# A change to a kernel

A Trainium2 kernel in raw Bass for eight cores. Each change is traced through the code before it is run; then its result is given, and at the end why.

## The inputs

From the reference program:

~~~python
kernel_name = 'mk_seq_preln_d1_jaxref_1024_644334'
def setup_inputs(seed: int = 0):
    np.random.seed(seed)
    _w = jnp.asarray
    def _L0_attn_setup():
        import jax, jax.numpy as jnp
        import numpy as np
        B, S, D = (4, 4096, 1024)
        key = jax.random.key(seed)
        ks = jax.random.split(key, 7)
        scale = 1.0 / np.sqrt(D)
        return {'x': jax.random.normal(ks[0], (B, S, D), dtype=jnp.float32), 'Wk': jax.random.normal(ks[1], (D, D), dtype=jnp.float32) * scale, 'bk': jax.random.normal(ks[2], (D,), dtype=jnp.float32) * scale, 'Wv': jax.random.normal(ks[3], (D, D), dtype=jnp.float32) * scale, 'bv': jax.random.normal(ks[4], (D,), dtype=jnp.float32) * scale, 'Wq': jax.random.normal(ks[5], (D, D), dtype=jnp.float32) * scale, 'bq': jax.random.normal(ks[6], (D,), dtype=jnp.float32) * scale}
    _L0_attn_in = _L0_attn_setup()
    def _L0_ffn_setup():
        import jax, jax.numpy as jnp
        import numpy as np
        MODEL_DIM = 1024
        HIDDEN = 2048
        NUM_GROUPS = 2
        EXPERTS_PER_GP = 4
        NUM_EXPERTS = NUM_GROUPS * EXPERTS_PER_GP
        TOP_K = 2
        B, T = (2, 2048)
        def _swiglu(x):
            a, b = jnp.split(x, 2, axis=-1)
            return jax.nn.silu(a) * b
        key = jax.random.key(seed)
        ks = jax.random.split(key, 7)
        s = 0.02
        return {'x': jax.random.normal(ks[0], (B, T, MODEL_DIM), jnp.float32), 'w_in': jax.random.normal(ks[1], (HIDDEN * 2, MODEL_DIM), jnp.float32) * s, 'w_out': jax.random.normal(ks[2], (MODEL_DIM, HIDDEN), jnp.float32) * s, 'w1': jax.random.normal(ks[3], (HIDDEN * 2, MODEL_DIM), jnp.float32) * s, 'w2': jax.random.normal(ks[4], (NUM_EXPERTS, MODEL_DIM, HIDDEN), jnp.float32) * s, 'wg': jax.random.normal(ks[5], (NUM_GROUPS, MODEL_DIM), jnp.float32) * s, 'we': jax.random.normal(ks[6], (NUM_EXPERTS, MODEL_DIM), jnp.float32) * s, 'gb': jnp.zeros((NUM_GROUPS,), jnp.float32), 'eb': jnp.zeros((NUM_EXPERTS,), jnp.float32)}
    _L0_ffn_in = _L0_ffn_setup()
    _d = {
        "L0_attn_x": _L0_attn_in["x"],
        "L0_attn_Wk": _L0_attn_in["Wk"],
        "L0_attn_bk": _L0_attn_in["bk"],
        "L0_attn_Wv": _L0_attn_in["Wv"],
        "L0_attn_bv": _L0_attn_in["bv"],
        "L0_attn_Wq": _L0_attn_in["Wq"],
        "L0_attn_bq": _L0_attn_in["bq"],
        "L0_ffn_w_in": _L0_ffn_in["w_in"],
        "L0_ffn_w_out": _L0_ffn_in["w_out"],
        "L0_ffn_w1": _L0_ffn_in["w1"],
        "L0_ffn_w2": _L0_ffn_in["w2"],
        "L0_ffn_wg": _L0_ffn_in["wg"],
        "L0_ffn_we": _L0_ffn_in["we"],
        "L0_ffn_gb": _L0_ffn_in["gb"],
        "L0_ffn_eb": _L0_ffn_in["eb"],
    }
    _x0 = _d["L0_attn_x"]
    _d["L0_attn_x"] = jax.random.normal(jax.random.fold_in(jax.random.key(seed), 1), (4, 8192, 1024), dtype=_x0.dtype)
    del _x0
    return _d
~~~

## The kernel

This version passes the check below. Parts that the changes do not touch are left out, as marked.

~~~python
import math
from collections import deque
from contextlib import ExitStack
import numpy as np
import ml_dtypes
import concourse.bass as bass
import concourse.mybir as mybir
from concourse.bass_utils import run_bass_kernel_spmd
F32 = mybir.dt.float32
BF16 = mybir.dt.bfloat16
I32 = mybir.dt.int32
ALU = mybir.AluOpType
ACTF = mybir.ActivationFunctionType
AX = mybir.AxisListType
BF = ml_dtypes.bfloat16
D = 1024
HID = 2048
NE = 8
NCORES = 8
BIG = 1e30
SB0 = 16640
C0 = 1.0 / 32.0
CLASSES = ((0, 1), (0, 2), (0, 3), (1, 3), (1, 2), (2, 3),
           (4, 5), (4, 6), (4, 7), (5, 7), (5, 6), (6, 7))
def _chunkmaj(a, p=128):
    R, C = a.shape
    return np.ascontiguousarray(
        a.reshape(R // p, p, C).transpose(1, 0, 2).reshape(p, (R // p) * C)
    )
def _make_consts():
    N = D
    j = np.arange(512, dtype=np.float64)
    f = np.concatenate([np.arange(0, 512, 2), np.arange(1, 512, 2)]).astype(np.float64)
    ang = 2.0 * np.pi * np.outer(j, f) / N
    cosm = np.cos(ang)
    sinm = np.sin(ang)
    alt = np.where(np.arange(N) % 2 == 0, 1.0, -1.0)
    ft = np.zeros((512, N), dtype=np.float64)
    ft[:, 0:256] = cosm[:, 0:256]
    ft[:, 256:512] = -sinm[:, 0:256]
    ft[:, 256] = alt[0:512]
    ft[:, 512:768] = cosm[:, 256:512]
    ft[:, 768:1024] = -sinm[:, 256:512]
    n_ = np.arange(512, dtype=np.float64)
    angn = 2.0 * np.pi * np.outer(f, n_) / N
    g = np.zeros((N, 512), dtype=np.float64)
    c = 1.0 / (N * math.sqrt(D))
    g[0, :] = c
    g[1:512, :] = math.sqrt(2.0) * np.cos(angn[1:512, :]) * c
    g[512, :] = alt[0:512] * c
    g[513:1024, :] = -math.sqrt(2.0) * np.sin(angn[1:512, :]) * c
    return {
        "ft": _chunkmaj(ft.astype(np.float32).astype(BF)),
        "gmat": _chunkmaj(g.astype(np.float32).astype(BF)),
        "ident": np.eye(128, dtype=np.float32),
        "ltri": np.triu(np.ones((128, 128), dtype=np.float32)),
    }
def _pieces_16(w):
    a = w.reshape(16, 128, 8, 128)
    return np.ascontiguousarray(a.transpose(0, 3, 2, 1).reshape(16, 128, 1024))
def build_nc(T=4096, TP=4096):
    assert T == 4096 and TP == 4096
    NT = T // 128
    NPT = TP // 128
    nc = bass.Bass("TRN2", target_bir_lowering=False)
    x_d = nc.dram_tensor("x", [T, D], F32, kind="ExternalInput")
    xp_d = nc.dram_tensor("xp", [TP, D], F32, kind="ExternalInput")
    mask_d = nc.dram_tensor("mask", [128, 1], F32, kind="ExternalInput")
    wk_d = nc.dram_tensor("Wk", [128, 8 * D], F32, kind="ExternalInput")
    wv_d = nc.dram_tensor("Wv", [128, 8 * D], F32, kind="ExternalInput")
    wq_d = nc.dram_tensor("Wq", [128, 8 * D], F32, kind="ExternalInput")
    bk_d = nc.dram_tensor("bk", [128, 8], F32, kind="ExternalInput")
    bv_d = nc.dram_tensor("bv", [128, 8], F32, kind="ExternalInput")
    bq_d = nc.dram_tensor("bq", [128, 8], F32, kind="ExternalInput")
    ft_d = nc.dram_tensor("ft", [128, 4 * D], BF16, kind="ExternalInput")
    gm_d = nc.dram_tensor("gmat", [128, 8 * 512], BF16, kind="ExternalInput")
    id_d = nc.dram_tensor("ident", [128, 128], F32, kind="ExternalInput")
    lt_d = nc.dram_tensor("ltri", [128, 128], F32, kind="ExternalInput")
    wia_d = nc.dram_tensor("w_inT_a", [16, 128, D], F32, kind="ExternalInput")
    wib_d = nc.dram_tensor("w_inT_b", [16, 128, D], F32, kind="ExternalInput")
    w1a_d = nc.dram_tensor("w1T_a", [16, 128, D], F32, kind="ExternalInput")
    w1b_d = nc.dram_tensor("w1T_b", [16, 128, D], F32, kind="ExternalInput")
    wo_d = nc.dram_tensor("w_outT", [128, 16 * D], F32, kind="ExternalInput")
    w2_d = nc.dram_tensor("w2T", [NE, 128, 16 * D], F32, kind="ExternalInput")
    wg_d = nc.dram_tensor("wgT", [128, 80], F32, kind="ExternalInput")
    gb_d = nc.dram_tensor("gbeb", [128, 10], F32, kind="ExternalInput")
    out_d = nc.dram_tensor("out", [T, D], F32, kind="ExternalOutput")
    x1s_d = nc.dram_tensor("x1s", [T, D], F32)
    hi_d = nc.dram_tensor("hi_s", [T, D], BF16)
    hs_d = nc.dram_tensor("hs_s", [NT, 128, 16, 128], BF16)
    y0_d = nc.dram_tensor("y0_s", [T, D], F32)
    rec_d = nc.dram_tensor("rec_s", [T, 16], F32)
    PE, DVE, ACT, SP, PL = nc.tensor, nc.vector, nc.scalar, nc.sync, nc.gpsimd
    with ExitStack() as glob:
        sem = lambda name: glob.enter_context(nc.semaphore(name))
        def at(name, kb, shape, dt):
            return nc.alloc_sbuf_tensor_at(name, shape, dt, offset=SB0 + int(kb * 1024))
        cofs = [204 * 1024]
        def cst(name, shape, dt):
            n = shape[1] * (2 if dt == BF16 else 4)
            o = cofs[0]
            cofs[0] += (n + 31) // 32 * 32
            assert SB0 + cofs[0] <= 229368
            return nc.alloc_sbuf_tensor_at(name, shape, dt, offset=SB0 + o)
        id_b = cst("id_b", [128, 128], BF16)
        lt_b = cst("lt_b", [128, 128], BF16)
        one_b = cst("one_b", [128, 128], BF16)
        e127 = cst("e127", [128, 128], BF16)
        mask_f = cst("mask_f", [128, 1], F32)
        bcol = cst("bcol", [128, 24], F32)
        bsd = cst("bsd", [128, 24], F32)
        wsum = cst("wsum", [128, 24], F32)
        vsd = cst("vsd", [128, 24], F32)
        m2c = cst("m2c", [128, 4], F32)
        negc = cst("negc", [128, 1], F32)
        posc = cst("posc", [128, 1], F32)
        eps_c = cst("eps_c", [128, 1], F32)
        wg_b = cst("wg_b", [128, 80], BF16)
        gbb = cst("gbb", [128, 10], F32)
        stats = cst("stats", [128, 12], F32)
        aggr = cst("aggr", [128, 8], F32)
        rcol = cst("rcol", [128, 8], F32)
        nrm = cst("nrm", [128, 4], F32)
        qsc = cst("qsc", [128, 4], F32)
        st2 = cst("st2", [128, 12], F32)
        ag2 = cst("ag2", [128, 4], F32)
        rc2 = cst("rc2", [128, 4], F32)
        fl = cst("fl", [128, 8], I32)
        code = cst("code", [128, 4 * NT], I32)
        pos_i = cst("pos_i", [128, NT], I32)
        tok_i = cst("tok_i", [128, NT], I32)
        P = [glob.enter_context(nc.psum_tensor(f"P{i}", [128, D], F32)) for i in range(4)]
        hiT = at("hiT", 0, [128, 8 * T], BF16)
        hiT3 = hiT.ap().rearrange("p (dc n) -> p dc n", dc=8)
        s_cst = sem("s_cst")
        s_ini = sem("s_ini")
        CST = 128
        DVE.memset(one_b[:, :], 1.0)
        DVE.memset(eps_c[:, :], 1e-5)
        DVE.memset(negc[:, :], -C0)
        DVE.memset(posc[:, :], C0)
        DVE.drain()
        DVE.engine_nop().then_inc(s_ini, 1)
        ACT.wait_ge(s_ini, 1)
        PE.wait_ge(s_ini, 1)
        s_ft = sem("s_ft")
        s_gm = sem("s_gm")
        s_w = [sem(f"s_w{i}") for i in range(3)]
        sv_ge = sem("sv_ge")
        sc_w = sem("sc_w")
        sv_w = sem("sv_w")
        st_mt = sem("st_mt")
        sv_mt = sem("sv_mt")
        st_o = sem("st_o")
        sc_cc = sem("sc_cc")
        sx = [sem(f"sx{i}") for i in range(6)]
        cnt_sp = {0: 0, 1: 0, 2: 0, 3: 0}
        ld_need = {}
        ss = [sem(f"ss{i}") for i in range(2)]
        st_f = sem("st_f")
        sc_f = sem("sc_f")
        sv_td = sem("sv_td")
        sv_st = sem("sv_st")
        sc_ln = sem("sc_ln")
        sv_ln = sem("sv_ln")
        st_xT = sem("st_xT")
        sc_xT = sem("sc_xT")
        st_k = sem("st_k")
        st_v = sem("st_v")
        st_q = sem("st_q")
        sc_k = sem("sc_k")
        sc_v = sem("sc_v")
        sc_cq = sem("sc_cq")
        sv_kv = sem("sv_kv")
        sv_cr = sem("sv_cr")
        st_m = sem("st_m")
        sc_m = sem("sc_m")
        sv_m = sem("sv_m")
        st_cm = sem("st_cm")
        sv_q1 = sem("sv_q1")
        sc_nm = sem("sc_nm")
        sv_sc = sem("sv_sc")
        sc_ap = sem("sc_ap")
        st_qT = sem("st_qT")
        sc_qT = sem("sc_qT")
        st_id = sem("st_id")
        sv_x1 = sem("sv_x1")
        sv_l2 = sem("sv_l2")
        sc_l2 = sem("sc_l2")
        sv_hi = sem("sv_hi")
        st_hT = sem("st_hT")
        sc_hT = sem("sc_hT")
        s_hst = [sem(f"s_hst{i}") for i in range(2)]
        with ExitStack() as stA:
            wtk_b = at("wtk_b", 64, [128, 8 * D], BF16)
            wtv_b = at("wtv_b", 80, [128, 8 * D], BF16)
            wtq_b = at("wtq_b", 96, [128, 8 * D], BF16)
            ps_tr, ps_kv, ps_q, ps_id = P
            psA16 = ps_tr[:, 0:512].bitcast(BF16)
            psB16 = ps_tr[:, 512:1024].bitcast(BF16)
            xf = at("xf", 144, [128, 4 * D], F32)
            xln_b = at("xln_b", 160, [128, 2 * D], BF16)
            xT_b = at("xT_b", 164, [128, 2 * D], BF16)
            cqs_b = at("cqs_b", 142, [128, D], BF16)
            with ExitStack() as stF:
                ftb = at("ftb", 112, [128, 4 * D], BF16)
                wch = at("wch", 120, [128, 6 * D], F32)
                wc_b = [at(f"wc{i}_b", 160 + 16 * i, [128, 8 * D], BF16) for i in range(2)]
                m_sb = at("m_sb", 176, [128, 8 * D], BF16)
                hh = at("hh", 168, [128, 2 * 4 * 512], BF16)
                junk = at("junk", 192, [128, 2 * D], BF16)
                zero_b = at("zero_b", 200, [128, 512], BF16)
# ... lines 213 to 218 left out
                def wsrc(p, k):
                    return wch[:, (p % 3 * 2 + k) * D:(p % 3 * 2 + k + 1) * D]
                def w_load(p):
                    if p >= 3:
                        PL.wait_ge(sv_w, p - 2)
                    w, jp = divmod(p, 4)
                    for k in range(2):
                        c = jp + 4 * k
                        PL.dma_start(wsrc(p, k), w_ds[w].ap()[:, c * D:(c + 1) * D]
                                     ).then_inc(s_w[p % 3], 16)
                def w_sum(p):
                    ACT.wait_ge(s_w[p % 3], 32 * (p // 3 + 1))
                    for k in range(2):
                        ai = ACT.activation(junk[:, k * D:(k + 1) * D], wsrc(p, k), ACTF.Identity, scale=-1.0 / D,
                                            accum_out=wsum[:, 2 * p + k:2 * p + k + 1])
                    ACT.drain()
                    ACT.nop().then_inc(sc_w, 1)
# ... lines 236 to 273 left out
                def fold_evac(g, ps):
                    w, dc = divmod(g, 8)
                    ACT.wait_ge(st_f, g + 1)
                    dst = wts[w][:, dc * D:(dc + 1) * D].rearrange("p (r e k) -> p e r k", r=2, e=2)
                    src = ps.ap().rearrange("p (e r k) -> p e r k", r=2, e=2)
                    ACT.activation(dst, src, ACTF.Identity,
                                   scale=math.sqrt(2.0) if w == 0 else 1.0).then_inc(sc_f, 1)
# ... lines 281 to 295 left out
                GTOT = NPT + NT
# ... lines 297 to 300 left out
                def xsrc(g):
                    return xf[:, (g % 4) * D:(g % 4 + 1) * D]
                def sp_load(g):
                    if g >= 4:
                        SP.wait_ge(*(done[g - 4] if g - 4 < NPT else (sv_td, g - 3 - NPT)))
                    ap = xp_t[g] if g < NPT else x_t[g - NPT]
                    s = sx[g % 4]
                    cnt_sp[g % 4] += 16
                    ld_need[g] = (s, cnt_sp[g % 4])
                    SP.dma_start(xsrc(g), ap).then_inc(s, 16)
                def d_stats(g):
                    DVE.wait_ge(*ld_need[g])
                    if g >= 4 and done[g - 4][0] is sc_ap:
                        DVE.wait_ge(*done[g - 4])
                    DVE.bn_stats(stats[:, 0:6], xsrc(g)[:, 0:512])
                    DVE.bn_stats(stats[:, 6:12], xsrc(g)[:, 512:1024])
                    DVE.drain()
                    DVE.bn_aggr(aggr[:, 2 * (g % 4):2 * (g % 4) + 2], stats[:, :])
                    DVE.drain()
                    DVE.engine_nop().then_inc(sv_st, 1)
# ... lines 321 to 377 left out
                BANK = [P[i // 2][:, (i % 2) * 512:(i % 2 + 1) * 512] for i in range(8)]
                STREAM = ((0, 0, 512, 0, 0), (0, 512, 1024, 1, 0), (1, 128, 640, 2, 0),
# ... lines 380 to 382 left out
                REST = ((5, 640, 1024, 7, 0), (7, 896, 1024, 7, 384))
# ... lines 384 to 395 left out
                def gram_evac(eng, part):
                    r, a, b, k, o = part
                    f = ACT.copy if eng is ACT else DVE.tensor_copy
                    return f(m_sb[:, r * D + a:r * D + b], BANK[k][:, o:o + b - a])
                def gram_tr(r, k):
                    b = BANK[k].bitcast(BF16)
                    for q in range(r + 1, 8):
                        mi = PE.transpose(b[:, (q - r - 1) * 128:(q - r) * 128],
                                          m_sb[:, r * D + q * 128:r * D + (q + 1) * 128], id_b[:, :])
                    mi.then_inc(st_mt, 1)
                    DVE.wait_ge(st_mt, r + 1)
                    DVE.tensor_copy(
                        m_sb.ap().rearrange("p (q n) -> p q n", q=8)[:, r + 1:8, r * 128:(r + 1) * 128],
                        b[:, 0:(7 - r) * 128].rearrange("p (q n) -> p q n", n=128)).then_inc(sv_mt, 1)
# ... lines 410 to 421 left out
                def a_evacX(t):
                    ACT.wait_ge(st_xT, t + 1)
                    if t >= 2:
                        ACT.wait_ge(st_v, 2 * (t - 1))
                    ACT.copy(xT_b[:, (t % 2) * D:(t % 2 + 1) * D], ps_kv[:, :]).then_inc(sc_xT, 1)
                def _pj(ps, xt, wt, dc, h):
                    return PE.matmul(ps[:, 512 * h:512 * (h + 1)],
                                     xt[:, dc * 128:(dc + 1) * 128],
                                     wt[:, dc * D + 512 * h: dc * D + 512 * (h + 1)],
                                     start=(dc == 0), stop=(dc == 7))
                def p_projK(t):
                    PE.wait_ge(sc_xT, t + 1)
                    xt = xT_b[:, (t % 2) * D:(t % 2 + 1) * D]
                    for dc in range(8):
                        for h in range(2):
                            mi = _pj(ps_kv, xt, wtk_b, dc, h)
                    mi.then_inc(st_k, 1)
                def p_projQ(t, h):
                    if t >= 1 and h == 0:
                        PE.wait_ge(sc_cq, t)
                    xt = xT_b[:, (t % 2) * D:(t % 2 + 1) * D]
                    for dc in range(8):
                        mi = _pj(ps_q, xt, wtq_b, dc, h)
                    if h == 1:
                        mi.then_inc(st_q, 1)
                def a_evacK(t):
                    ACT.wait_ge(st_k, t + 1)
                    if t >= 1:
                        ACT.wait_ge(sv_kv, t)
                    ACT.copy(kvs_b[:, 0:D], ps_kv[:, :]).then_inc(sc_k, 1)
                def p_projV(t):
# ... lines 453 to 456 left out
                    elif t >= 2:
                        PE.wait_ge(sv_x1, t - 1)
                    xt = xT_b[:, (t % 2) * D:(t % 2 + 1) * D]
                    for h in range(2):
# ... lines 461 to 463 left out
                def a_evacV(t, h):
                    ACT.wait_ge(st_v, 2 * t + h + 1)
                    ACT.copy(kvs_b[:, D + 512 * h:D + 512 * (h + 1)],
                             ps_id[:, 512 * h:512 * (h + 1)]).then_inc(sc_v, 1)
# ... lines 468 to 488 left out
                def d_products(t):
                    DVE.wait_ge(sc_v, 2 * t + 1)
                    if t >= 2:
                        DVE.wait_ge(st_cm, t - 1)
                    cmul(kv_b[:, (t % 2) * D:(t % 2 + 1) * D],
                         kvs_b[:, 0:D], kvs_b[:, D:2 * D], (sc_v, 2 * t + 2))
                    DVE.engine_nop().then_inc(sv_kv, 1)
# ... lines 496 to 511 left out
                def a_evacC(t):
                    ACT.wait_ge(st_cm, t + 1)
                    if t >= 1:
                        ACT.wait_ge(sv_q1, t)
                    ACT.copy(cqs_b[:, 0:D], ps_tr[:, :]).then_inc(sc_cc, 1)
                def a_evacQ(t):
                    ACT.wait_ge(st_q, t + 1)
                    if t >= 1:
                        ACT.wait_ge(sv_q1, t)
                    ACT.copy(cq2_b[:, :], ps_q[:, :]).then_inc(sc_cq, 1)
                def d_queried(t):
                    DVE.wait_ge(sc_cc, t + 1)
                    DVE.wait_ge(sc_cq, t + 1)
                    if t >= 1:
                        DVE.wait_ge(sc_nm, t)
                        DVE.wait_ge(st_qT, t)
                    cmul(qd_b[:, :], cqs_b[:, 0:D], cq2_b[:, :], conj=True)
                    DVE.engine_nop().then_inc(sv_q1, 1)
                def a_norm(t):
                    ACT.wait_ge(sv_q1, t + 1)
                    if t >= 1:
                        ACT.wait_ge(sv_sc, t)
                    ACT.activation(sq_f[:, :], qd_b[:, :], ACTF.Square, accum_out=nrm[:, 0:1])
                def a_norm2(t):
                    ACT.drain()
                    ACT.activation(nrm[:, 1:2], nrm[:, 0:1], ACTF.Ln)
                    ACT.drain()
                    ACT.activation(nrm[:, 2:3], nrm[:, 1:2], ACTF.Exp, scale=0.5)
                    ACT.drain()
                    ACT.nop().then_inc(sc_nm, 1)
                def d_qsc(t):
                    r = 2 * (t % 2)
                    DVE.wait_ge(sc_nm, t + 1)
                    DVE.tensor_scalar(nrm[:, 3:4], nrm[:, 2:3], 1e-9, None, ALU.add)
                    DVE.drain()
                    DVE.reciprocal(qsc[:, r:r + 1], nrm[:, 3:4])
                    DVE.drain()
                    DVE.tensor_scalar(qsc[:, r + 1:r + 2], qsc[:, r:r + 1], -1.0, None, ALU.mult)
                    DVE.drain()
                    DVE.engine_nop().then_inc(sv_sc, 1)
                def p_trQ(t):
                    PE.wait_ge(sv_q1, t + 1)
                    PE.wait_ge(sc_cq, t + 1)
                    for cc in range(8):
                        mi = PE.transpose(psA16[:, cc * 128:(cc + 1) * 128],
                                          qd_b[:, cc * 128:(cc + 1) * 128], id_b[:, :])
                    mi.then_inc(st_qT, 1)
                def a_evacQn(t):
                    ACT.wait_ge(st_qT, t + 1)
                    if t >= 1:
                        ACT.wait_ge(st_id, t)
                    ACT.copy(qT_b[:, :], psA16).then_inc(sc_qT, 1)
                def p_idft(t):
# ... lines 565 to 569 left out
                    else:
                        PE.wait_ge(sv_x1, t)
                    for h in range(2):
                        for i, fc in enumerate((0, 1, 4, 5)):
# ... lines 574 to 579 left out
                def d_x1(t):
# ... lines 581 to 598 left out
                    DVE.drain()
                    DVE.engine_nop().then_inc(sv_x1, 1)
                    DVE.engine_nop().then_inc(sv_td, 1)
                SP.wait_ge(s_w[0], 32)
# ... lines 603 to 605 left out
                def ln_step():
                    pt = ntile[0]
                    ntile[0] += 1
                    sp_load(pt + 3)
                    if pt in on_act:
                        a_lnapply(pt)
                    else:
                        d_apply(pt)
                    d_stats(pt + 2)
                    if pt + 1 not in on_act:
                        a_lnexp(pt + 1)
                def fold_w(w):
                    for g in range(8 * w, 8 * w + 8):
                        if g >= 4:
                            PE.wait_ge(sc_f, g - 3)
                        fold(g, P[g % 4])
                def evac2(i):
                    for g in (2 * i, 2 * i + 1):
                        fold_evac(g, P[g % 4])
# ... lines 625 to 695 left out
                def osum(dc):
                    PE.wait_ge(sv_m, dc + 1)
                    q = (dc % 2) * 2048
                    for j in range(4):
                        mi = PE.matmul(acc_ps[j], one_b[:, :], hh[:, q + j * 512:q + (j + 1) * 512],
                                       start=(dc == 0), stop=(dc == 7))
                    mi.then_inc(st_o, 1)
# ... lines 703 to 732 left out
            def d_st2(t):
                r = t % 2
                x1 = x1_sb[:, r * D:(r + 1) * D]
                DVE.bn_stats(st2[:, 0:6], x1[:, 0:512])
                DVE.bn_stats(st2[:, 6:12], x1[:, 512:1024])
                DVE.drain()
                DVE.bn_aggr(ag2[:, 2 * r:2 * r + 2], st2[:, :])
                DVE.drain()
                DVE.engine_nop().then_inc(sv_l2, 1)
            def a_ln2(t):
                r = t % 2
                ACT.wait_ge(sv_l2, t + 1)
                if t >= 2:
                    ACT.wait_ge(sv_hi, t - 1)
                ACT.activation(rc2[:, 2 * r + 1:2 * r + 2], ag2[:, 2 * r + 1:2 * r + 2],
                               ACTF.Ln, bias=eps_c[:, 0:1])
                ACT.drain()
                ACT.activation(rc2[:, 2 * r:2 * r + 1], rc2[:, 2 * r + 1:2 * r + 2],
                               ACTF.Exp, scale=-0.5)
                ACT.drain()
                ACT.nop().then_inc(sc_l2, 1)
            def d_hi(t):
                r = t % 2
                DVE.wait_ge(sc_l2, t + 1)
                if t >= 2:
                    DVE.wait_ge(s_hst[r], 16 * (t // 2))
                    DVE.wait_ge(st_hT, t - 1)
                DVE.tensor_scalar(hi_b[r][:, :], x1_sb[:, r * D:(r + 1) * D],
                                  ag2[:, 2 * r:2 * r + 1], rc2[:, 2 * r:2 * r + 1],
                                  ALU.subtract, ALU.mult)
                DVE.drain()
                DVE.engine_nop().then_inc(sv_hi, 1)
            def p_trH(t, bank=psB16):
                PE.wait_ge(sv_hi, t + 1)
                PE.wait_ge(sc_cq, min(t + 2, NT))
                r = t % 2
                for cc in range(8):
                    mi = PE.transpose(bank[:, cc * 128:(cc + 1) * 128],
                                      hi_b[r][:, cc * 128:(cc + 1) * 128],
                                      id_b[:, :])
                mi.then_inc(st_hT, 1)
            def a_evacH(t, bank=psB16):
                ACT.wait_ge(st_hT, t + 1)
                ACT.copy(hiT3[:, :, t * 128:(t + 1) * 128],
                         bank.rearrange("p (dc n) -> p dc n", dc=8)).then_inc(sc_hT, 1)
            def sp_hi(t):
                r = t % 2
                SP.wait_ge(sv_hi, t + 1)
                SP.dma_start(hi_t[t], hi_b[r][:, :]).then_inc(s_hst[r], 16)
            def sp_x1(t):
                SP.wait_ge(sv_x1, t + 1)
                SP.dma_start(x1s_t[t, :, :], x1_sb[:, (t % 2) * D:(t % 2 + 1) * D]
                             ).then_inc(ss[t % 2], 16)
            p_trX(0)
            a_evacX(0)
            p_projK(0)
            a_evacK(0)
            p_projQ(0, 0)
            p_projQ(0, 1)
            p_projV(0)
            a_evacV(0, 0)
            a_evacV(0, 1)
            d_products(0)
            for t in range(NT - 1):
                g = NPT + t
                if g + 3 < GTOT:
                    sp_load(g + 3)
                p_cum(t)
                a_evacC(t)
                p_trX(t + 1)
                a_evacX(t + 1)
                if t >= 1:
                    p_idft(t - 1)
                a_evacQ(t)
                p_projK(t + 1)
                p_projV(t + 1)
                p_projQ(t + 1, 0)
                if g + 2 < GTOT:
                    d_stats(g + 2)
                    a_lnapply(g + 2)
                if t >= 1:
                    d_qsc(t - 1)
                    d_x1(t - 1)
                    d_st2(t - 1)
                    sp_x1(t - 1)
                d_queried(t)
                a_evacK(t + 1)
                if t >= 1:
                    a_ln2(t - 1)
                    d_hi(t - 1)
                    sp_hi(t - 1)
                a_evacV(t + 1, 0)
                a_evacV(t + 1, 1)
                a_norm(t)
                if t >= 1:
                    p_trH(t - 1)
                    a_evacH(t - 1)
                p_trQ(t)
                a_evacQn(t)
                a_norm2(t)
                p_projQ(t + 1, 1)
                d_products(t + 1)
        s_wi = [sem(f"s_wi{i}") for i in range(4)]
        s_wo = sem("s_wo")
        st_s1 = sem("st_s1")
        sc_sil = sem("sc_sil")
        sv_g1 = sem("sv_g1")
        st_y = sem("st_y")
        sv_y = sem("sv_y")
        s_xl = [sem(f"s_xl{i}") for i in range(4)]
        s_yo = [sem(f"s_yo{i}") for i in range(4)]
        st_rt = sem("st_rt")
        sv_rt = sem("sv_rt")
        sc_rt = sem("sc_rt")
        sp_io = sem("sp_io")
        s_rec = sem("s_rec")
        s_rs = sem("s_rs")
        s_ga = [sem(f"s_ga{i}") for i in range(3)]
        st_sT = sem("st_sT")
        sc_sT = sem("sc_sT")
        s_hso = [sem(f"s_hso{i}") for i in range(2)]
        s_hg = [sem(f"s_hg{i}") for i in range(8)]
        s_hs = [sem(f"s_hs{i}") for i in range(4)]
        s_we = [sem(f"s_we{e}") for e in range(NE)]
        sv_t = sem("sv_t")
        s_emp = [sem(f"s_emp{j}") for j in range(4)]
        s_ful = [sem(f"s_ful{j}") for j in range(4)]
        s_fre = [sem(f"s_fre{j}") for j in range(4)]
        s_sc = [sem(f"s_sc{i}") for i in range(4)]
        s_ag = [sem(f"s_ag{i}") for i in range(4)]
        gT = at("gT", 64, [128, 16 * 2048], BF16)
        wo_b = at("wo_b", 128, [128, 16 * D], BF16)
        x1r = at("x1r", 160, [128, 4 * D], F32)
        gat = at("gat", 176, [128, 3 * D], BF16)
        recs = at("recs", 182, [128, NT * 16], F32)
        wir = at("wir", 184, [128, 4 * 2 * D], BF16)
        WS = (4 * D, 6 * D, 0, 2 * D)
        sil = at("sil", 200, [128, 4 * 512], BF16)
        hst = [at(f"hst{i}", 64 + 16 * i, [128, NT * 256], BF16) for i in range(2)]
        wR = at("wR", 0, [128, 160 * 512], BF16)
        hsr = at("hsr", 64, [128, 4 * 2048], BF16)
        acc = at("acc", 160, [128, 4 * D], F32)
        SLOT = [128 * 512, 96 * 512, 0, 32 * 512]
        rofs = [160 * 1024, 176 * 1024]
        def rtile(name, n, dt=F32, late=0):
            o = rofs[late]
            rofs[late] += (n * (2 if dt == BF16 else 4) + 31) // 32 * 32
            assert rofs[late] <= (176, 182)[late] * 1024
            return nc.alloc_sbuf_tensor_at(name, [128, n], dt, offset=SB0 + o)
        def b3(t, k):
            return t.ap().rearrange("p (t k) -> p t k", k=k)
        def bc(ap, k):
            return ap.broadcast_to((128, NT, k))
        gl = b3(rtile("gl", NT * 10), 10)
        gd = rtile("gd", NT * 2)
        ge = rtile("ge", NT * 2)
        sel1 = b3(rtile("sel1", NT), 1)
        gmx = b3(rtile("gmx", NT), 1)
        gsm = b3(rtile("gsm", NT), 1)
        m8 = b3(rtile("m8", NT), 1)
        es = b3(rtile("es", NT), 1)
        c1 = b3(rtile("c1", NT), 1)
        pen = b3(rtile("pen", NT * 2), 2)
        outm = b3(rtile("outm", NT * 2), 2)
        msk_t = rtile("msk", NT * 8)
        eex_t = rtile("eex", NT * 8)
        p8 = b3(rtile("p8", NT * 8), 8)
        q_t = rtile("q", NT * 8)
        oh1_t = rtile("oh1", NT * 8)
        oh2_t = rtile("oh2", NT * 8)
        msk, eex, q8, oh1, oh2 = [b3(t, 8) for t in (msk_t, eex_t, q_t, oh1_t, oh2_t)]
        rec = b3(rtile("rec", NT * 16, late=1), 16)
        cls = rtile("cls", 12 * NT, BF16)
        tot = rtile("tot", 12 * NT)
        scn = rtile("scn", 12 * NT)
        posf = b3(rtile("posf", NT), 1)
        ind = rtile("ind", NT * 8, BF16, late=1)
        need = rtile("need", NT * 8, late=1)
        tmp = rtile("tmp", NT * 8, late=1)
        iotas = []
        tcol = rtile("tcol", 256, late=1)
        ones = rtile("ones", 12 * NT)
        desc = b3(rtile("desc", 8), 8)
        fe = rtile("fe", 8, late=1)
        bnd = PL.alloc_register("bnd")
        PL.reg_mov(bnd, T - 1)
        rq = deque()
        cnt = {"v": 0, "c": 0, "t": 0}
        def dv(f, hand=False):
            def run():
                i = f()
                DVE.drain()
                if hand:
                    DVE.engine_nop().then_inc(sv_rt, 1)
            rq.append(run)
            if hand:
                cnt["v"] += 1
            return cnt["v"]
        def build_routing():
            TT, TS, STT = DVE.tensor_tensor, DVE.tensor_scalar, DVE.scalar_tensor_tensor
            RX = AX.X
            def iota(pat, base, mult, n, dst):
                k = len(iotas)
                src = rtile(f"ii{k}", n, I32)
                iotas.append((pat, base, mult, n, src[:, :]))
                dv(lambda: DVE.tensor_copy(dst, src[:, :]))
            rec_f = rec.rearrange("p t k -> p (t k)")
            rq.append(lambda: DVE.wait_ge(st_hT, NT))
            for r in range(2):
                rq.append(lambda r=r: DVE.wait_ge(s_hst[r], 16 * (NT // 2)))
            rq.append(lambda: DVE.wait_ge(sp_io, 3))
            dv(lambda: DVE.memset(rec_f, 0.0))
            dv(lambda: DVE.memset(ones[:, :], 1.0))
            iota([[128, NT]], 0, 1, NT, rec[:, :, 0])
            iota([[1, NT], [0, 8]], 1, 0, 256, tcol[:, :])
            iota([[-1, 8]], 8, 0, 8, desc[:, 0, :])
            def first():
                DVE.wait_ge(st_rt, 1)
                return TT(gl, P[2][:, 0:320].rearrange("p (t k) -> p t k", k=10),
                          gbb.ap().rearrange("p (o k) -> p o k", o=1).broadcast_to((128, NT, 10)),
                          ALU.add)
            dv(first)
            dv(lambda: TT(sel1, gl[:, :, 1:2], gl[:, :, 0:1], ALU.is_gt))
            dv(lambda: TT(gmx, gl[:, :, 1:2], gl[:, :, 0:1], ALU.max))
            dv(lambda: TT(b3(gd, 2), gl[:, :, 0:2], bc(gmx, 2), ALU.subtract))
            dv(lambda: TS(pen[:, :, 0:1], sel1, -BIG, None, ALU.mult))
            dv(lambda: TS(pen[:, :, 1:2], sel1, 1.0, BIG, ALU.subtract, ALU.mult))
            dv(lambda: DVE.tensor_copy(outm[:, :, 0:1], sel1))
            dv(lambda: TS(outm[:, :, 1:2], sel1, -1.0, 1.0, ALU.mult, ALU.add))
            for g in range(2):
                dv(lambda g=g: TT(msk[:, :, 4 * g:4 * g + 4], gl[:, :, 2 + 4 * g:6 + 4 * g],
                                  bc(pen[:, :, g:g + 1], 4), ALU.add))
            dv(lambda: DVE.reduce_max(m8[:, :, 0], msk, axis=RX))
            h1 = dv(lambda: TT(msk, msk, bc(m8, 8), ALU.subtract), hand=True)
            def exps():
                ACT.wait_ge(sv_rt, h1)
                ACT.activation(ge[:, :], gd[:, :], ACTF.Exp)
                ACT.activation(eex_t[:, :], msk_t[:, :], ACTF.Exp)
                ACT.drain()
                ACT.nop().then_inc(sc_rt, 1)
                DVE.wait_ge(sc_rt, 1)
            rq.append(exps)
            ge3 = b3(ge, 2)
            dv(lambda: TT(gsm, ge3[:, :, 0:1], ge3[:, :, 1:2], ALU.add))
            dv(lambda: DVE.reduce_sum(es[:, :, 0], eex, axis=RX))
# ... lines 978 to 997 left out
            def prefix():
                PE.wait_ge(sv_rt, hp)
                PE.matmul(P[2][:, 512:896], lt_b[:, :], cls[:, :], start=True, stop=True)
                PE.matmul(P[3][:, 0:384], one_b[:, :], cls[:, :], start=True, stop=True
                          ).then_inc(st_rt, 1)
                DVE.wait_ge(st_rt, 2)
# ... lines 1004 to 1012 left out
            def scatter():
                PL.wait_ge(sv_rt, hs_)
                for t in range(NT):
                    PL.indirect_dma_start(
                        rec_d[:, :], bass.IndirectOffsetOnAxis(ap=pos_i[:, t:t + 1], axis=0),
                        rec[:, t, :], None, bounds_check=bnd, oob_is_err=True
                    ).then_inc(s_rec, 16)
                SP.wait_ge(s_rec, 16 * NT)
                SP.dma_start(b3(recs, 16), rec_d.ap().rearrange("(t p) k -> p t k", p=128)
                             ).then_inc(s_rs, 16)
# ... lines 1023 to 1029 left out
            def totals():
                PE.wait_ge(sv_rt, hn)
                PE.wait_ge(sv_y, 16)
                PE.matmul(P[3][:, 512:768], one_b[:, :], ind[:, :], start=True, stop=True
                          ).then_inc(st_rt, 1)
                DVE.wait_ge(st_rt, 3)
# ... lines 1036 to 1039 left out
            dv(lambda: STT(code3, need3[:, :, 4:8], 2.0, need3[:, :, 0:4], ALU.mult, ALU.add))
            dv(lambda: TT(tmp[:, :], need[:, :], tcol[:, :], ALU.mult))
            dv(lambda: DVE.tensor_reduce(fe[:, 0:8], tmp.ap().rearrange("p (t e) -> p e t", e=8),
                                         axis=RX, op=ALU.max))
            cnt["fin"] = dv(lambda: DVE.tensor_copy(fl[:, :], fe[:, :]), hand=True)
        def pump(n):
            for _ in range(n):
                if rq and rq[0] is not None:
                    rq.popleft()()
        build_routing()
        RFIN, RTOK, RPOS = cnt["fin"], cnt["tok"], cnt["pos"]
        def s1_end(gi):
            return 4 * (gi + 1) if gi < 32 else 128 + 8 * (gi - 31)
        def w_load(gi):
            s = gi % 4
            if gi >= 4:
                PL.wait_ge(st_s1, s1_end(gi - 4))
            hc = gi % 16
            pa, pb = (wia_d, wib_d) if gi < 32 else (w1a_d, w1b_d)
            PL.dma_start(wir[:, WS[s]: WS[s] + D], pa.ap()[hc]).then_inc(s_wi[s], 16)
            PL.dma_start(wir[:, WS[s] + D: WS[s] + 2 * D], pb.ap()[hc]).then_inc(s_wi[s], 16)
        def ab_banks(k):
            return [b[:, (k % 2) * 512:(k % 2 + 1) * 512] for b in (P[1:3] if k < 4 else P[0:2])]
        def ab_pe(gi, k, rhs, first):
            s = gi % 4
            pa, pb = ab_banks(k)
            if first:
                PE.wait_ge(s_wi[s], 32 * (gi // 4 + 1))
            if k >= 2:
                PE.wait_ge(sv_g1, k - 1)
            for dc in range(8):
                PE.matmul(pa, wir[:, WS[s] + dc * 128: WS[s] + (dc + 1) * 128], rhs(dc),
                          start=(dc == 0), stop=(dc == 7))
            for dc in range(8):
                mi = PE.matmul(pb, wir[:, WS[s] + D + dc * 128: WS[s] + D + (dc + 1) * 128],
                               rhs(dc), start=(dc == 0), stop=(dc == 7))
            mi.then_inc(st_s1, 1)
        def ab_act(k):
            sl = sil[:, (k % 4) * 512:(k % 4 + 1) * 512]
            ACT.wait_ge(st_s1, k + 1)
            ACT.activation(sl, ab_banks(k)[0], ACTF.Silu).then_inc(sc_sil, 1)
        def ab_dve(k, dst):
            DVE.wait_ge(sc_sil, k + 1)
            dst(sil[:, (k % 4) * 512:(k % 4 + 1) * 512], ab_banks(k)[1]).then_inc(sv_g1, 1)
        def ab_step(gi, k, rhs, dst, first):
            ab_pe(gi, k, rhs, first)
            ab_act(k)
            ab_dve(k, dst)
        def s_rhs(k):
            o = k // 64 * 2048 + k % 4 * 512
            return lambda dc: hiT[:, dc * T + o: dc * T + o + 512]
        def s_dst(k):
            go = k // 4 % 16 * 2048 + k % 4 * 512
            return lambda sl, pb: DVE.tensor_mul(gT[:, go:go + 512], sl, pb)
        def gates():
            PE.wait_ge(s_cst, CST)
            for t in range(NT):
                for dc in range(8):
                    mi = PE.matmul(P[2][:, 10 * t:10 * t + 10],
                                   hiT[:, dc * T + t * 128: dc * T + (t + 1) * 128],
                                   wg_b[:, dc * 10:(dc + 1) * 10],
                                   start=(dc == 0), stop=(dc == 7))
            mi.then_inc(st_rt, 1)
        x1t_d = x1s_d.ap().rearrange("(n p) d -> n p d", p=128)
        y0_t = y0_d.ap().rearrange("(n p) d -> n p d", p=128)
        def x1_load(m):
            s = m % 4
            if m >= 4:
                SP.wait_ge(s_yo[s], 16 * (m // 4))
            SP.dma_start(x1r[:, s * D:(s + 1) * D], x1t_d[m]).then_inc(s_xl[s], 16)
        def y_tile(m):
            ps = P[2 + m % 2]
            s = m % 4
            i = m % 16
            if m == 0:
                PE.wait_ge(s_wo, 32)
                PE.wait_ge(sv_rt, RPOS)
            if i == 0:
                PE.wait_ge(sv_g1, 64 * (m // 16 + 1))
            if m >= 2:
                PE.wait_ge(sv_y, m - 1)
            for hc in range(16):
                for h in range(2):
                    mi = PE.matmul(ps[:, 512 * h:512 * (h + 1)],
                                   gT[:, hc * 2048 + i * 128: hc * 2048 + (i + 1) * 128],
                                   wo_b[:, hc * D + 512 * h: hc * D + 512 * (h + 1)],
                                   start=(hc == 0), stop=(hc == 15))
            mi.then_inc(st_y, 1)
            DVE.wait_ge(st_y, m + 1)
            DVE.wait_ge(s_xl[s], 16 * (m // 4 + 1))
            DVE.tensor_add(x1r[:, s * D:(s + 1) * D], x1r[:, s * D:(s + 1) * D], ps[:, :]
                           ).then_inc(sv_y, 1)
            SP.wait_ge(sv_y, m + 1)
            SP.dma_start(y0_t[m], x1r[:, s * D:(s + 1) * D]).then_inc(s_yo[s], 16)
        def gather(t):
            s = t % 3
            if t >= 3:
                PL.wait_ge(st_sT, t - 2)
            PL.indirect_dma_start(
                gat[:, s * D:(s + 1) * D], None, hi_d[:, :],
                bass.IndirectOffsetOnAxis(ap=tok_i[:, t:t + 1], axis=0),
                bounds_check=bnd, oob_is_err=True).then_inc(s_ga[s], 16)
        def sorted_tr(t):
            s = t % 3
            b = P[t % 4 // 2][:, (t % 2) * 512:(t % 2 + 1) * 512].bitcast(BF16)
            PE.wait_ge(s_ga[s], 16 * (t // 3 + 1))
            if t == 0:
                PE.wait_ge(sv_g1, 128)
            if t >= 4:
                PE.wait_ge(sc_sT, t - 3)
            for cc in range(8):
                mi = PE.transpose(b[:, cc * 128:(cc + 1) * 128],
                                  gat[:, s * D + cc * 128: s * D + (cc + 1) * 128], id_b[:, :])
            mi.then_inc(st_sT, 1)
            ACT.wait_ge(st_sT, t + 1)
            ACT.copy(hiT3[:, :, t * 128:(t + 1) * 128],
                     b.rearrange("p (dc n) -> p dc n", dc=8)).then_inc(sc_sT, 1)
        PL.wait_ge(sv_cr, 1)
        for gi in range(2):
            w_load(gi)
        PL.wait_ge(sv_hi, NT)
        PL.wait_ge(st_id, NT)
        for pat, base, mult, n, dst in iotas:
            PL.iota(dst, pat, base=base, channel_multiplier=mult).then_inc(sp_io, 1)
        for r in range(2):
            PL.wait_ge(ss[r], 16 * (NT // 2))
            PL.wait_ge(s_hst[r], 16 * (NT // 2))
        w_load(2)
        for h2 in range(2):
            PL.dma_start(wo_b[:, h2 * 8 * D:(h2 + 1) * 8 * D],
                         wo_d.ap()[:, h2 * 8 * D:(h2 + 1) * 8 * D]).then_inc(s_wo, 16)
        z = NT - 1
        p_cum(z)
        a_evacC(z)
        p_idft(z - 1)
        a_evacQ(z)
        PE.wait_ge(sc_k, NT)
        PE.wait_ge(sc_cq, NT)
        PE.wait_ge(sc_hT, z - 1)
        ab_pe(0, 0, s_rhs(0), True)
        ab_pe(0, 1, s_rhs(1), False)
        d_qsc(z - 1)
        d_x1(z - 1)
        d_st2(z - 1)
        sp_x1(z - 1)
        ab_act(0)
        a_ln2(z - 1)
        ab_dve(0, s_dst(0))
        d_queried(z)
        d_hi(z - 1)
        sp_hi(z - 1)
        ab_act(1)
        a_norm(z)
        ab_dve(1, s_dst(1))
        ab_pe(0, 2, s_rhs(2), False)
        p_trH(z - 1)
        a_evacH(z - 1)
        p_trQ(z)
        a_evacQn(z)
        a_norm2(z)
        ab_act(2)
        d_qsc(z)
        ab_dve(2, s_dst(2))
        ab_pe(0, 3, s_rhs(3), False)
        p_idft(z)
        ab_act(3)
        ab_dve(3, s_dst(3))
        d_x1(z)
        d_st2(z)
        a_ln2(z)
        d_hi(z)
        sp_x1(z)
        sp_hi(z)
        PE.wait_ge(sc_qT, NT)
        PE.wait_ge(sc_hT, z)
        for c in range(2):
            for hc in range(16):
                gi = c * 16 + hc
                w_load(gi + 3)
                for nb in range(4):
                    k = gi * 4 + nb
                    if gi == 16 and nb == 0:
                        DVE.wait_ge(st_y, 16)
                    if gi >= 1:
                        ab_step(gi, k, s_rhs(k), s_dst(k), nb == 0)
                    if gi >= 2:
                        pump(2)
                if gi == 1:
                    PE.wait_ge(sv_g1, 4)
                    p_trH(NT - 1, P[2][:, 0:512].bitcast(BF16))
                    a_evacH(NT - 1, P[2][:, 0:512].bitcast(BF16))
                    PE.wait_ge(sc_hT, NT)
                    gates()
            pump(1000)
            if c == 0:
                rq.popleft()
                SP.wait_ge(sv_rt, RPOS)
                for m in range(3):
                    x1_load(m)
            else:
                PL.wait_ge(sv_rt, RTOK)
                for t in range(3):
                    gather(t)
            for i in range(16):
                m = c * 16 + i
                if m + 3 < NT:
                    x1_load(m + 3)
                y_tile(m)
                if c == 1:
                    for t in (2 * i, 2 * i + 1):
                        sorted_tr(t)
                        if t + 3 < NT:
                            gather(t + 3)
        def e_load(e):
            o = SLOT[e % 4]
            for h2 in range(2):
                PL.dma_start(wR[:, o + h2 * 8 * D: o + (h2 + 1) * 8 * D],
                             w2_d.ap()[e, :, h2 * 8 * D:(h2 + 1) * 8 * D]).then_inc(s_we[e], 16)
        def hs_load(t):
            s = t % 4
            if t >= 4:
                SP.wait_ge(sv_t, t - 3)
            if t % 4 == 0:
                SP.wait_ge(s_hg[t // 4], 16)
            SP.dma_start(hsr[:, s * 2048:(s + 1) * 2048],
                         hs_d.ap()[t].rearrange("p h n -> p (h n)")).then_inc(s_hs[s], 16)
        def acc_load(t):
            s = t % 4
            if t >= 4:
                PL.wait_ge(s_sc[s], 16 * (t // 4))
            PL.indirect_dma_start(
                acc[:, s * D:(s + 1) * D], None, y0_d[:, :],
                bass.IndirectOffsetOnAxis(ap=tok_i[:, t:t + 1], axis=0),
                bounds_check=bnd, oob_is_err=True).then_inc(s_ag[s], 16)
        PE.wait_ge(sc_sT, NT)
        for hc in range(16):
            gi = 32 + hc
            if gi + 3 < 48:
                w_load(gi + 3)
            if hc == 0:
                PL.wait_ge(st_y, NT)
                e_load(0)
                e_load(1)
            pr = hc // 2
            h3 = hst[pr % 2].ap().rearrange("p (t h n) -> p t h n", t=NT, h=2)
            for nb in range(8):
                k = 128 + hc * 8 + nb
                if hc == 0 and nb == 0:
                    DVE.wait_ge(st_y, NT)
                if hc % 2 == 0 and nb == 0 and pr >= 2:
                    DVE.wait_ge(s_hso[pr % 2], 16 * (pr // 2))
                r4 = lambda ap: ap.rearrange("p (t n) -> p t n", n=128)
                ab_step(gi, k, lambda dc: hiT[:, dc * T + nb * 512: dc * T + (nb + 1) * 512],
                        lambda sl, pb: DVE.tensor_mul(h3[:, nb * 4:nb * 4 + 4, hc % 2, :],
                                                      r4(sl), r4(pb)), nb == 0)
                if hc == 15:
                    SP.wait_ge(sv_g1, k + 1)
                    SP.dma_start(
                        hs_d.ap()[4 * nb:4 * nb + 4, :, 14:16, :].rearrange("t p h n -> p t (h n)"),
                        hst[1].ap().rearrange("p (t n) -> p t n", t=NT)[:, 4 * nb:4 * nb + 4, :]
                    ).then_inc(s_hg[nb], 16)
                    if nb == 4:
                        SP.wait_ge(s_hso[0], 64)
                        SP.wait_ge(s_hso[1], 48)
                        for t in range(3):
                            hs_load(t)
            if hc == 12:
                for s in range(4):
                    PL.wait_ge(s_yo[s], 16 * (NT // 4))
                for t in range(3):
                    acc_load(t)
            if hc % 2 == 1 and hc < 15:
                SP.wait_ge(sv_g1, 128 + 8 * (hc + 1))
                SP.dma_start(hs_d.ap()[:, :, hc - 1:hc + 1, :].rearrange("t p h n -> p t (h n)"),
                             hst[pr % 2].ap().rearrange("p (t n) -> p t n", t=NT)
                             ).then_inc(s_hso[pr % 2], 16)
        PL.wait_ge(st_s1, 256)
        e_load(2)
        e_load(3)
        for eng in (PE, DVE, PL):
            eng.wait_ge(sv_rt, RFIN)
        code_pe = [PE.alloc_register(f"code_pe{j}") for j in range(4)]
        code_dve = [DVE.alloc_register(f"code_dve{j}") for j in range(4)]
        last = [PL.alloc_register(f"last{j}") for j in range(4)]
        PL.reg_load(last, fl[0:1, 0:4])
        last_dve = [DVE.alloc_register(f"last_dve{j}") for j in range(4)]
        DVE.reg_load(last_dve, fl[0:1, 0:4])
        for j in range(4):
            DVE.engine_nop().then_inc(s_emp[j], 1)
        for j in range(4):
            with PL.If_eq(last[j], 0):
                PL.wait_ge(s_we[j], 32)
                e_load(4 + j)
            PL.end_ifs()
        def pe_visit(t, e):
            s, j = t % 4, e % 4
            PE.wait_ge(s_we[e], 32)
            PE.wait_ge(s_hs[s], 16 * (t // 4 + 1))
            PE.wait_ge(s_emp[j], 1)
            PE.nop().then_inc(s_emp[j], -1)
            for hc in range(16):
                for h in range(2):
                    mi = PE.matmul(P[j][:, 512 * h:512 * (h + 1)],
                                   hsr[:, s * 2048 + hc * 128: s * 2048 + (hc + 1) * 128],
                                   wR[:, SLOT[j] + hc * D + 512 * h: SLOT[j] + hc * D + 512 * (h + 1)],
                                   start=(hc == 0), stop=(hc == 15))
            mi.then_inc(s_ful[j], 1)
        def dve_visit(t, e):
            s, j = t % 4, e % 4
            DVE.wait_ge(s_ful[j], 1)
            DVE.engine_nop().then_inc(s_ful[j], -1)
            DVE.wait_ge(s_ag[s], 16 * (t // 4 + 1))
            a = acc[:, s * D:(s + 1) * D]
            DVE.scalar_tensor_tensor(a, P[j][:, :], recs[:, t * 16 + 1 + e: t * 16 + 2 + e], a,
                                     ALU.mult, ALU.add)
            DVE.drain()
            DVE.engine_nop().then_inc(s_emp[j], 1)
            if e < 4:
                with DVE.If_eq(last_dve[j], t + 1):
                    DVE.engine_nop().then_inc(s_fre[j], 1)
                DVE.end_ifs()
        def visits(eng, one, codes, t):
            eng.reg_load(codes, code[0:1, 4 * t:4 * t + 4])
            for j in range(4):
                with eng.If_ne(codes[j], 0):
                    with eng.If_ne(codes[j], 2):
                        one(t, j)
                    with eng.If_ne(codes[j], 1):
                        one(t, j + 4)
                    eng.end_ifs()
                eng.end_ifs()
        PE.wait_ge(sv_y, NT)
        PE.wait_ge(sv_g1, 256)
        for t in range(NT):
            if t + 3 < NT:
                hs_load(t + 3)
            visits(PE, pe_visit, code_pe, t)
            visits(DVE, dve_visit, code_dve, t)
# ... lines 1378 to 1391 left out
        for s in range(4):
            SP.wait_ge(s_sc[s], 16 * (NT // 4))
        for e in range(NE):
            SP.wait_ge(s_we[e], 32)
    return nc
def kernel(L0_attn_x, L0_attn_Wk, L0_attn_bk, L0_attn_Wv, L0_attn_bv,
# ... lines 1398 to 1400 left out
    T = S // 2
    xf = np.ascontiguousarray(np.asarray(L0_attn_x, dtype=np.float32)).reshape(Bsz * S, D)
    consts = _make_consts()
    def colmaj(v):
        return np.ascontiguousarray(np.asarray(v, dtype=np.float32).reshape(8, 128).T)
# ... lines 1406 to 1412 left out
    shared_w = {
# ... lines 1414 to 1422 left out
        "w2T": np.ascontiguousarray(np.stack(
            [_chunkmaj(np.ascontiguousarray(w2[e].T)) for e in range(NE)])),
        "wgT": _chunkmaj(np.ascontiguousarray(wgT)),
        "gbeb": np.ascontiguousarray(np.broadcast_to(np.concatenate(
# ... lines 1427 to 1448 left out
~~~

## The check

Each version is built for the chip and then run in the instruction-level simulator with its race detector on. The run must end, and the outputs must be finite and agree with the reference within bounds. A version can fail by a data race, a semaphore race, a deadlock, NaN or inf, wrong values, a read of memory that it has not written, or a refusal by the build. The simulator fills memory that was never written with NaN and refuses most reads of bytes that still belong to an earlier tile.

## Change 1, to the kernel above

~~~diff
--- before.py
+++ after.py
@@ -89,6 +89,7 @@
     hi_d = nc.dram_tensor("hi_s", [T, D], BF16)
     hs_d = nc.dram_tensor("hs_s", [NT, 128, 16, 128], BF16)
     y0_d = nc.dram_tensor("y0_s", [T, D], F32)
+    w2b_d = nc.dram_tensor("w2_s", [NE, 128, 16 * D], BF16)
     rec_d = nc.dram_tensor("rec_s", [T, 16], F32)
     PE, DVE, ACT, SP, PL = nc.tensor, nc.vector, nc.scalar, nc.sync, nc.gpsimd
     with ExitStack() as glob:
@@ -854,6 +855,7 @@
         s_hg = [sem(f"s_hg{i}") for i in range(8)]
         s_hs = [sem(f"s_hs{i}") for i in range(4)]
         s_we = [sem(f"s_we{e}") for e in range(NE)]
+        s_c2 = [sem(f"s_c2{i}") for i in range(2)]
         sv_t = sem("sv_t")
         s_emp = [sem(f"s_emp{j}") for j in range(4)]
         s_ful = [sem(f"s_ful{j}") for j in range(4)]
@@ -1157,6 +1159,16 @@
         PL.wait_ge(sv_cr, 1)
         for gi in range(2):
             w_load(gi)
+        for e in range(NE):
+            for h2 in range(2):
+                n = 2 * e + h2
+                if n >= 2:
+                    PL.wait_ge(sv_x1, 2 * n - 3)
+                    PL.wait_ge(s_c2[n % 2], 16 * (n // 2))
+                PL.dma_start(w2b_d.ap()[e, :, h2 * 8 * D:(h2 + 1) * 8 * D],
+                             w2_d.ap()[e, :, h2 * 8 * D:(h2 + 1) * 8 * D]).then_inc(s_c2[n % 2], 16)
+        for i in range(2):
+            PL.wait_ge(s_c2[i], 16 * NE)
         PL.wait_ge(sv_hi, NT)
         PL.wait_ge(st_id, NT)
         for pat, base, mult, n, dst in iotas:
@@ -1254,7 +1266,7 @@
             o = SLOT[e % 4]
             for h2 in range(2):
                 PL.dma_start(wR[:, o + h2 * 8 * D: o + (h2 + 1) * 8 * D],
-                             w2_d.ap()[e, :, h2 * 8 * D:(h2 + 1) * 8 * D]).then_inc(s_we[e], 16)
+                             w2b_d.ap()[e, :, h2 * 8 * D:(h2 + 1) * 8 * D]).then_inc(s_we[e], 16)
         def hs_load(t):
             s = t % 4
             if t >= 4:
~~~

### Trace

1. The diff by hunk.
   - Hunk 1 adds the internal DRAM tensor `w2b_d`, named `w2_s`, shape [8, 128, 16384], BF16.
   - Hunk 2 adds two semaphores, `s_c2[0]` and `s_c2[1]`, named `s_c20` and `s_c21`.
   - Hunk 3 adds 16 DRAM-to-DRAM DMAs on PL, from `w2_d` (F32) to `w2b_d` (BF16). They sit between the first two `w_load` calls and `PL.wait_ge(sv_hi, NT)`, with waits on `sv_x1` and `s_c2`.
   - Hunk 4 makes `e_load` read `w2b_d` instead of `w2_d`. The destination `wR` and the semaphore `s_we[e]` stay.

2. Hunk 1, legality and size. The tensor holds 8*128*16384*2 = 33,554,432 bytes of HBM, small beside 24 GiB. It is declared in the same form as `hs_d` and `y0_d`, without a kind. The printed tensor names include `w2T` but no other `w2_s`. No SBUF or PSUM byte moves.

3. Hunk 2, semaphore count. The printed list gives 57 up to `s_hst`. Then `s_wi` 4, six from `s_wo` to `sv_y`, `s_xl` and `s_yo` 8, six from `st_rt` to `s_rs`, `s_ga` 3, `st_sT` and `sc_sT` 2, `s_hso` 2, `s_hg` 8, `s_hs` 4, `s_we` 8, `sv_t` 1, twelve for `s_emp`, `s_ful` and `s_fre`, and eight for `s_sc` and `s_ag` bring it to 129. Two more make 131. Unseen lines could hold a few others, beside the 256 on the core, of which some are reserved.

4. Hunk 3, the operands. Each copy takes `w2_d.ap()[e, :, h2 * 8 * D:(h2 + 1) * 8 * D]`, which is 128 rows of 8192 F32 elements, 32 KiB each. The destination has the same indices and 128 rows of 8192 BF16 elements, 16 KiB each. For h2 = 1 the columns are 8192 to 16384, exactly the end of the row; e runs to 7. Shapes match and nothing leaves either tensor. Is the cast legal? The DMA is issued from `PL`; the Trainium skill (DMA: Bandwidth & Descriptors) ties a cast during DMA to the GpSimd queue, so this is the right issuer. The last dim is contiguous and the leading dim is 128, so descriptors are few long runs and not one per element.

5. Hunk 3, the counts on `s_c2`.
   - n = 0 and n = 1 issue without waits, each on its own semaphore.
   - n = 2 waits `s_c2[0] >= 16`, which only copy 0 can supply, then adds 16. n = 3 does the same on `s_c2[1]` after copy 1.
   - n = 8 waits `s_c2[0] >= 64`. Copies 0, 2, 4, 6 have been issued there, 4*16 = 64, so all four must have landed.
   - n = 15 waits `s_c2[1] >= 112`; copies 1, 3, ..., 13 are seven, 7*16 = 112.
   - The last loop waits `16 * NE` = 128 on each; eight copies per parity give 128.
   Could two copies in flight share a semaphore, so that partial engine increments satisfy a wait early? Each new copy on a parity is preceded by a wait for the full count of all its predecessors, so only one is in flight per semaphore. No partial count can stand in for a full one.

6. Hunk 3, the pacing waits. `PL.wait_ge(sv_x1, 2 * n - 3)` asks for 1 at n = 2, 3 at n = 3, 13 at n = 8 and 27 at n = 15. `d_x1` issues `DVE.engine_nop().then_inc(sv_x1, 1)` after a drain, once per tile, 32 in all. Only DVE increments it in the printed lines, and the printed waits on it are all `wait_ge`, so an extra reader on PL disturbs nobody. The value 27 comes from `d_x1(26)`, issued in the main loop at t = 27. It is reachable.

7. Can PL waiting there close a cycle? The middle of `d_x1` is left out, as are `p_idft` and others. What did PL do in that span before? It sat at `PL.wait_ge(sv_hi, NT)`. `sv_hi` reaches 32 only after `d_hi(31)`, which follows `d_x1(31)` in DVE's stream. So `sv_x1` had to reach 32 while PL issued nothing after `w_load(1)`. Therefore no event up to `sv_x1 = 27` depends on later PL work. The early use of weights in the tail is `ab_pe(0, 0, ...)` to `ab_pe(0, 3, ...)`, all gi = 0, whose two DMAs are issued by `w_load(0)` ahead of the new loop. The first user of slot 1 is gi = 1, also issued ahead. The `s_c2` waits depend only on the copies themselves, which read an external input. No cycle forms.

8. Work pushed later on PL: the iotas, `w_load(2)` and the `wo_b` loads. The iotas are consumed behind `DVE.wait_ge(sp_io, 3)`; slot 2 behind `PE.wait_ge(s_wi[s], 32 * (gi // 4 + 1))`; `wo_b` behind `PE.wait_ge(s_wo, 32)`. Each consumer waits for a semaphore and not for a time, so lateness only stalls them. The guards in front of those writes, `sv_hi`, `st_id`, `ss` and `s_hst`, all remain after the new block in the same order.

9. Does the new block touch SBUF that phase A still uses? The sixteen copies have DRAM on both sides, so `ftb`, `xf`, `x1_sb` and the rest are not operands. The descriptor rings lie in the carveout below the kernel's tiles; `SB0 = 16640` leaves the first 16 KiB alone. With at most two copies of 128 rows each outstanding, plus the four from the two `w_load` calls, ring pressure is no greater in kind than from the existing `w_load` and `e_load` stream.

10. Hunk 4, write before read in `w2b_d`. Who writes the bytes `e_load(e)` reads? Copies 2e and 2e+1, covering columns 0 to 8192 and 8192 to 16384 of all 128 rows of expert e. Queue position alone would not order the DMAs, and the skill warns of exactly that for two DMAs on one engine. Here PL executes `PL.wait_ge(s_c2[i], 16 * NE)` for both parities before any later PL instruction, and each semaphore can reach 128 only when its eight copies have landed. `e_load(0)` and `e_load(1)` at hc = 0, `e_load(2)` and `e_load(3)` after `st_s1`, and the conditional `e_load(4 + j)` are all issued on PL later. So write and read are ordered, e = 7 included. Nothing writes `w2b_d` again, so there is no reverse hazard.

11. Hunk 4, values and counts. Source and destination are now both BF16, legal on PL. The F32 to BF16 rounding occurs once, in the copy instead of in the load, and the index layout is identical, so `wR` gets the expert's weights in the same order and precision. `s_we[e]` still gets two increments of 16, matching `wait_ge(s_we[e], 32)`. The slot guards `PL.wait_ge(st_y, NT)`, `PL.wait_ge(st_s1, 256)` and the `s_we` wait before the conditional load are untouched.

12. Python names: the new loops bind `e`, `h2`, `n`, `i`. The printed closures take `e` as a parameter or use their own locals, and the iotas loop rebinds `n`. Nothing late-bound picks up a wrong value.

13. Weighing. No fault followed from any step. The riskiest new access is the read of `w2b_d` in `e_load`, closed by the two final `s_c2` waits for 128. The next is the pacing wait on `sv_x1`, closed by the old wait on `sv_hi`, which implied it. What remains is unknown builder behaviour for a casting DRAM-to-DRAM copy, which the issuing engine permits. The forecast is a pass.

Verdict before the run: it passes the check (chance of passing: 93 in 100).

### Result

The version passed the check.

## Why change 1 passed

A near version failed with a semaphore race:

~~~text
SemaphoreRace: Pool (I-8746) waits for semaphore $208 s_c2 >= 16, which can be met by Pool (I-8743) (incremented it to 16) and also by Pool (I-8744) (incremented it to 32): on hardware the wait may pass after either.
~~~

From that version to this one:

~~~diff
--- before.py
+++ after.py
@@ -856,5 +856,5 @@
         s_hs = [sem(f"s_hs{i}") for i in range(4)]
         s_we = [sem(f"s_we{e}") for e in range(NE)]
-        s_c2 = sem("s_c2")
+        s_c2 = [sem(f"s_c2{i}") for i in range(2)]
         sv_t = sem("sv_t")
         s_emp = [sem(f"s_emp{j}") for j in range(4)]
@@ -1165,8 +1165,9 @@
                 if n >= 2:
                     PL.wait_ge(sv_x1, 2 * n - 3)
-                    PL.wait_ge(s_c2, 16 * (n - 1))
+                    PL.wait_ge(s_c2[n % 2], 16 * (n // 2))
                 PL.dma_start(w2b_d.ap()[e, :, h2 * 8 * D:(h2 + 1) * 8 * D],
-                             w2_d.ap()[e, :, h2 * 8 * D:(h2 + 1) * 8 * D]).then_inc(s_c2, 16)
-        PL.wait_ge(s_c2, 16 * 2 * NE)
+                             w2_d.ap()[e, :, h2 * 8 * D:(h2 + 1) * 8 * D]).then_inc(s_c2[n % 2], 16)
+        for i in range(2):
+            PL.wait_ge(s_c2[i], 16 * NE)
         PL.wait_ge(sv_hi, NT)
         PL.wait_ge(st_id, NT)
~~~

The weak spot is the pacing of the sixteen casting copies into `w2b_d`: two are in flight at once, and each DMA raises its semaphore by 16 in pieces from engines that finish independently. The near version counted both on one `s_c2`. Its message names a Pool wait for `>= 16` that I-8743 (to 16) or I-8744 (to 32) can meet. The wait is `PL.wait_ge(s_c2, 16 * (n - 1))` at n = 2, the only one that asks for 16, and copies 0 and 1 are the only increments of `s_c2` issued before it.

This version uses `s_c2[n % 2]` with `16 * (n // 2)`. Before copy n is issued, every earlier copy of its parity must have added its full 16: 16 at n = 2, 64 at n = 8, 112 at n = 15. Only one copy per semaphore is ever outstanding. The Trainium skill's advice is one semaphore per in-flight DMA slot (DMA: Bandwidth & Descriptors); what the message reports is that the wait for `>= 16` may pass after either copy.

The reads in `e_load` come later on PL than `PL.wait_ge(s_c2[i], 16 * NE)`, where 8 copies per parity make 128, so all of `w2b_d` has landed. The near version's final wait for 256 also needed every copy; its fault lay in the pacing waits. Waiting on `sv_x1` adds no cycle: PL already waited for `sv_hi` to reach 32, which `d_x1(31)` precedes on DVE.

The trace in hindsight. The forecast was right. Step 5 decided it, by asking whether two copies could share a count and showing one in flight per semaphore; step 10 closed the read of `w2b_d`. The recounts hold: 129 printed semaphores and 131 after the change, 33,554,432 bytes, and waits of 16, 64, 112 and 128. Step 9's claim that ring pressure is "no greater in kind" was a guess, with no ring count behind it; the simulator pass does not settle that for a chip (not run). Step 7 named left-out parts of `d_x1` and `p_idft` but rested on the old `sv_hi` wait, which is printed. The result settles for the build and simulator that the casting DRAM-to-DRAM copy from PL is accepted.

To carry over. When a change streams DMAs with two in flight and paces them by waits on intermediate counts, check that every DMA on the semaphore that a wait does not count is ordered after the wait or after the DMAs that it counts, and that the reader's wait needs the full count of every copy.
